# A change to a kernel

A Trainium2 kernel in Tile. Each change is traced through the code before it is run; then its result is given, and at the end why.

## The inputs

From the reference program:

~~~python
kernel_name = 'mk_xattn_ffn_d2_seqx_r4_f62e88'
~~~

The reference program's inputs, by name, type and shape:

~~~text
x: float32 [4, 1024, 256]
ctx_768: float32 [4, 64, 192]
mask_BxS2_bk0: bool [4, 64]
L0_xattn_W_q: float32 [256, 512]
L0_xattn_W_k: float32 [192, 512]
L0_xattn_W_v: float32 [192, 512]
L0_xattn_W_o: float32 [512, 256]
L0_xattn_b_o: float32 [256]
L0_ffn_Wr: float32 [256, 8]
L0_ffn_W1: float32 [8, 256, 1024]
L0_ffn_W2: float32 [8, 1024, 256]
L1_xattn_w_q: float32 [256, 1024]
L1_xattn_w_k: float32 [192, 1024]
L1_xattn_w_v: float32 [192, 1024]
L1_xattn_w_o: float32 [1024, 256]
L1_xattn_b_o: float32 [256]
L1_ffn_Wg: float32 [256, 8]
L1_ffn_W11: float32 [8, 256, 512]
L1_ffn_W12: float32 [8, 256, 512]
L1_ffn_W2: float32 [8, 512, 256]
~~~

## The kernel

This version passes the check below. Parts that the changes do not touch are left out, as marked.

~~~python
from contextlib import nullcontext
import concourse.bass as bass
import concourse.tile as tile
from concourse import mybir
from concourse.bass import ds
from concourse.masks import make_identity
F32 = mybir.dt.float32
F16 = mybir.dt.float16
BF16 = mybir.dt.bfloat16
I32 = mybir.dt.int32
U8 = mybir.dt.uint8
AF = mybir.ActivationFunctionType
ALU = mybir.AluOpType
AX = mybir.AxisListType
PSUM = bass.MemoryType.PSUM
DRAM = bass.MemoryType.DRAM
T = 4096
D = 256
NT = T // 128
E = 8
CAP = 640
HA = 384
MAXT = (2 * T + E * 127) // 128
G = 4
DX = D + 2
DV = D + E
XS = 640 // 128 + 1
RG = 8
WAVES = (2 * RG - E + 1, 2 * RG, 2 * RG, MAXT - 6 * RG + E - 1)
EPS = 1e-5
S_X = 2.0 ** 11
S_R = 2.0 ** 8
S_M = 2.0 ** 10
S_P = 2.0 ** 12
S_V = 2.0 ** 8
S_L = S_P * S_V
S_WR = S_L / S_R
S_A = 2.0 ** 10
# ... lines 39 to 43 left out
NEG = -(2.0 ** 100)
TM = {}
def tm(name, default):
    return TM.get(name, default)
class Net:
    def __init__(self, tc, a, out):
        self.tc, self.nc, self.a, self.out = tc, tc.nc, a, out
    def at(self, t, fn, *args):
        self.ev.append((t, len(self.ev), fn, args))
    def core(self, t, fn, *args):
        def go():
            with self.tc.issue_after(self.tail) if self.tail else nullcontext():
                self.tail = fn(*args).ins
        go.__name__ = fn.__name__
        self.at(t, go)
    def emit(self):
        ev, self.ev = self.ev, []
        for _, _, fn, args in sorted(ev, key=lambda x: x[:2]):
            fn(*args)
    def split(self, hi, lo, src, scale):
        nc = self.nc
        nc.scalar.activation(hi, src, AF.Copy, scale=scale)
        nc.vector.scalar_tensor_tensor(lo, src, scale, hi, ALU.mult, ALU.subtract)
    def mm3(self, out, pairs, first=True, last=True):
        nc = self.nc
        n = len(pairs)
        for i, (ah, al, bh, bl) in enumerate(pairs):
            nc.tensor.matmul(out, ah, bh, start=first and i == 0, stop=False)
            nc.tensor.matmul(out, ah, bl, start=False, stop=False)
            r = nc.tensor.matmul(out, al, bh, start=False, stop=last and i == n - 1)
        return r
    def pmm(self):
        return self.ps.tile([128, 512], F32, name="mm", tag="mm", bufs=3)
    def ptr(self):
        return self.ps.tile([128, 512], F32, name="tr", tag="tr", bufs=3)
    def pacc(self):
        return self.ps.tile([128, DV], F32, name="acc", tag="acc", bufs=2)
    def pair_rows(self, t, i):
        return t[i * 128:(i + 2) * 128, :].rearrange("(k p) d -> p k d", p=128)
    def consts(self, cp):
        nc = self.nc
        t = lambda shape, dt, name: cp.tile(shape, dt, name=name)
# ... lines 86 to 128 left out
    def ctx_setup(self, cp, st):
        nc = self.nc
        cx = st.tile([128, 2, 192], F32, name="cx")
        nc.sync.dma_start(cx, self.a["ctx_768"].rearrange("b k c -> (b k) c").rearrange("(r p) c -> p r c", p=128))
        self.cTh = cp.tile([96, 2, 256], F16, name="cTh")
        self.cTl = cp.tile([96, 2, 256], F16, name="cTl")
# ... lines 135 to 141 left out
    def router_setup(self, cp, st, w, name):
        nc = self.nc
        f = st.tile([128, 2, E], F32, name="wr" + name)
# ... lines 145 to 148 left out
        wr = cp.tile([128, 2, E], F32, name="wrc" + name)
        nc.vector.tensor_tensor(wr, f, ps[:, None, 0:E].to_broadcast([128, 2, E]), ALU.subtract)
        h = cp.tile([128, 2, E], F16, name="wrh" + name)
        l = cp.tile([128, 2, E], F16, name="wrl" + name)
        self.split(h, l, wr, S_WR)
        return wr, h, l
    def block_diagonal(self, st):
        self.bd = {}
        for n in ("kh", "kl", "vh", "vl"):
            t = self.bd[n] = st.tile([128, 4, 4, 2, 64], F16, name="bd" + n)
            self.nc.vector.memset(t[0:64, :, :, 1, :], 0.0)
            self.nc.vector.memset(t[64:128, :, :, 0, :], 0.0)
    def attn_setup(self, st, t0, dt, Mh, Ml, Vh, Vl, wq, wk, wv, wo, bo, wr, H, first=False):
        nc = self.nc
        kv, bd, s = {}, self.bd, {}
        def load():
            for n, w, shape in (("k", wk, [96, 2, 512]), ("q", wq, [128, 2, 512]), ("v", wv, [96, 2, 512]),
                                ("o", wo, [128, 4, 256])):
                f = s["f" + n] = st.tile(shape, F32, name="w" + n, tag="wf", bufs=4)
                nc.sync.dma_start(f, w.rearrange("(c p) n -> p c n", p=shape[0]))
            s["b"] = st.tile([1, DV], F32, name="bo", tag="bo")
            nc.sync.dma_start(s["b"][:, 0:D], bo[None, :])
            s["bc"] = st.tile([128, 2], F32, name="boc", tag="boc")
            nc.sync.dma_start(s["bc"], bo.rearrange("(c p) -> p c", p=128))
        def convert(n):
            for x in "hl":
                s[n + x] = st.tile([96, 2, 512], F16, name="w" + n + x, tag="w" + n + x)
            for c in range(2):
                self.split(s[n + "h"][:, c, :], s[n + "l"][:, c, :], s["f" + n][:, c, :], S_A)
        def convert_o():
            for x in "hl":
                s["o" + x] = st.tile([128, 4, DV], F16, name="wo" + x, tag="wo" + x)
                s["b" + x] = st.tile([1, DV], F16, name="bo" + x, tag="bo" + x)
            for j in (0, 2):
                self.split(s["oh"][:, j:j + 2, 0:D], s["ol"][:, j:j + 2, 0:D], s["fo"][:, j:j + 2, :], S_A)
        def woT(jj):
            if jj == 0:
                s["oT"] = st.tile([128, 4, 2, 128], F32, name="woT", tag="woT")
            ps = self.ptr()
            for j in range(2):
                for c in range(2):
                    nc.tensor.transpose(ps[:, j * 256 + c * 128:j * 256 + c * 128 + 128],
                                        s["fo"][:, 2 * jj + j, c * 128:(c + 1) * 128], self.ident)
            nc.scalar.copy(s["oT"][:, 2 * jj:2 * jj + 2].rearrange("p j c n -> p (j c n)"), ps)
        def wor():
            ps = self.pacc()
            for j in range(4):
                for c in range(2):
                    nc.tensor.matmul(ps[:, j * E:(j + 1) * E], s["oT"][:, j, c, :], wr()[:, c, :],
                                     start=c == 0, stop=c == 1)
            for c in range(2):
                nc.tensor.matmul(ps[0:1, 4 * E:5 * E], s["bc"][:, c:c + 1], wr()[:, c, :], start=c == 0, stop=c == 1)
            self.split(s["oh"][:, :, D:], s["ol"][:, :, D:], ps[:, 0:4 * E].rearrange("p (j e) -> p j e", j=4), S_A)
            nc.vector.tensor_copy(s["b"][:, D:], ps[0:1, 4 * E:5 * E])
            self.split(s["bh"], s["bl"], s["b"], S_V * S_A / 64.0 / H)
        def wqT(jj):
            if jj == 0:
                for x in "hl":
                    s["q" + x] = st.tile([128, 4, 256], F16, name="wq" + x, tag="wq" + x)
            if True:
# ... lines 209 to 214 left out
                mq = st.tile([128, 2], F32, name="mq", tag="mq", bufs=2)
                nc.vector.tensor_reduce(mq, v, AX.X, ALU.add)
                qc = st.tile([128, 2, 256], F32, name="qc", tag="qc")
# ... lines 218 to 237 left out
        def m(j, c, b0):
            ps = self.pmm()
            cs = slice(c * 128, (c + 1) * 128)
            js = slice(j * 128, (j + 1) * 128)
            self.mm3(ps[:, b0 * 128:], [(s["qh"][:, j, cs], s["ql"][:, j, cs], f(bd["kh"][:, j, b0:]), f(bd["kl"][:, j, b0:]))])
            self.split(Mh[:, b0:, c, js], Ml[:, b0:, c, js], ps[:, b0 * 128:].rearrange("p (b n) -> p b n", n=128), sm)
        def m0(c):
            ps = self.pmm()
            cs = slice(c * 128, (c + 1) * 128)
            for j in range(4):
                self.mm3(ps[:, j * 128:(j + 1) * 128],
                         [(s["qh"][:, j, cs], s["ql"][:, j, cs], f(bd["kh"][:, j, 0:1]), f(bd["kl"][:, j, 0:1]))])
            self.split(Mh[:, 0, c, :], Ml[:, 0, c, :], ps, sm)
        def vo_mm(o, j, b, cs):
            f = lambda t: t[:, j, b].rearrange("p h k -> p (h k)")
            self.mm3(o, [(f(bd["vh"]), f(bd["vl"]), s["oh"][:, j, cs], s["ol"][:, j, cs])], last=False)
            nc.tensor.matmul(o, self.row64, s["bh"][:, cs], start=False, stop=False)
            nc.tensor.matmul(o, self.row64, s["bl"][:, cs], start=False, stop=True)
        def vr(j):
            ps = self.pacc()
            for b in range(4):
                vo_mm(ps[:, b * E:(b + 1) * E], j, b, slice(D, DV))
            self.split(Vh[:, :, j, D:], Vl[:, :, j, D:], ps[:, 0:4 * E].rearrange("p (b e) -> p b e", b=4), 1.0 / S_A)
        def vo(b, jj):
            ps = self.pmm()
            for j in range(2):
                vo_mm(ps[:, j * 256:(j + 1) * 256], 2 * jj + j, b, slice(0, D))
            js = slice(2 * jj, 2 * jj + 2)
            self.split(Vh[:, b, js, 0:D], Vl[:, b, js, 0:D], ps.rearrange("p (j n) -> p j n", j=2), 1.0 / S_A)
        at = lambda t, fn, *args: self.at(t0 + t * dt, fn, *args)
# ... lines 268 to 292 left out
    def stats(self, t, xs, mv, then=None):
        nc, s = self.nc, {}
        def stat():
            s["st"] = self.sp.tile([128, 2, 6], F32, name="lnst", tag="lnst", bufs=3)
            for k, x in enumerate(xs()):
                nc.vector.bn_stats(s["st"][:, k, :], x)
        def aggr():
            for k, m in enumerate(mv()):
                nc.vector.bn_aggr(m, s["st"][:, k, :])
            if then:
                then()
        self.at(t, stat)
        self.at(t + 0.4, aggr)
    def var_pair(self, t, xs, var):
        nc = self.nc
        def one(k):
            j = self.sp.tile([128, D], BF16, name="junk", tag="junk", bufs=1)
            nm = self.sp.tile([128, 1], F32, name="lnnm", tag="lnnm", bufs=2)
            nc.scalar.activation(j, xs()[k], AF.Copy, scale=-(D ** -1.5), accum_out=nm)
            nc.scalar.activation(j, xs()[k], AF.Square, scale=D ** -0.5, bias=nm, accum_out=var()[:, k:k + 1])
        self.at(t, one, 0)
        self.at(t + 0.5, one, 1)
    def rstd(self, out, var, scale):
        nc = self.nc
        nc.gpsimd.tensor_scalar(out, var, EPS, scale ** -2, ALU.add, ALU.mult)
        nc.gpsimd.tensor_tensor(out, out, self.mhalf[:, 0:out.shape[-1]], ALU.pow)
    def xT_pair(self, t, xn, out):
        nc, s = self.nc, {}
        def tr():
            s["ps"] = self.ptr()
            v = s["ps"].rearrange("p (c t n) -> p c t n", c=2, t=2)
            for k, x in enumerate(xn()):
                for c in range(2):
                    r = nc.tensor.transpose(v[:, c, k, :], x[:, c * 128:(c + 1) * 128], self.ident)
            return r
        f = lambda t: t.rearrange("p c t n -> p (c t n)")
        def hi():
            s["h"] = self.sp.tile([128, 2, 2, 128], F16, name="xTh", tag="xTh", bufs=4)
            nc.scalar.activation(f(s["h"]), s["ps"], AF.Copy, scale=S_R)
        def lo():
            l = self.sp.tile([128, 2, 2, 128], F16, name="xTl", tag="xTl", bufs=4)
            nc.vector.scalar_tensor_tensor(f(l), s["ps"], S_R, f(s["h"]), ALU.mult, ALU.subtract)
            out(s["h"], l)
# ... lines 336 to 338 left out
    def attn_unit(self, a, t, x, rs, m, bias, acc, first, last, wr=None, lg=None, res=None, cb=None):
        nc, s = self.nc, {}
        flat = lambda t: t.rearrange("p h k -> p (h k)")
        def sim():
            s["sim"] = self.pmm()
            (xh, xl), (Mh, Ml, _, _) = x(), m()
            r = self.mm3(s["sim"], [(xh[:, c, :], xl[:, c, :], Mh[:, c, :], Ml[:, c, :]) for c in range(2)],
                         last=bias is None)
            if bias is not None:
                r = nc.tensor.matmul(s["sim"], self.onesb, bias(), start=False, stop=True)
            return r
        def mx():
            s["e"] = self.sp.tile([128, 8, 64], F32, name="e", tag="e", bufs=self.nbuf)
            nc.scalar.copy(flat(s["e"]), s["sim"])
            s["mx"] = self.sp.tile([128, 8], F32, name="mx", tag="mx", bufs=4)
            nc.vector.tensor_reduce(s["mx"], s["sim"].rearrange("p (h k) -> p h k", h=8), AX.X, ALU.max)
        def sub():
            nc.gpsimd.tensor_tensor(s["e"], s["e"], s["mx"][:, :, None].to_broadcast([128, 8, 64]), ALU.subtract)
        def exp():
            nc.scalar.activation(s["e"], s["e"], AF.Exp, scale=rs())
        def add():
            s["sm"] = self.sp.tile([128, 8], F32, name="sme", tag="sme", bufs=4)
            nc.vector.tensor_reduce(s["sm"], s["e"], AX.X, ALU.add)
            nc.vector.reciprocal(s["sm"], s["sm"])
        def mul():
            nc.gpsimd.tensor_tensor(s["e"], s["e"], s["sm"][:, :, None].to_broadcast([128, 8, 64]), ALU.mult)
        def tr():
            ef = flat(s["e"])
            s["pt"] = self.ptr()
            for j in range(4):
                r = nc.tensor.transpose(s["pt"][:, j * 128:(j + 1) * 128], ef[:, j * 128:(j + 1) * 128], self.ident)
            return r
        def hi():
            s["ph"] = self.sp.tile([128, 512], F16, name="ph", tag="ph", bufs=self.nbuf - 1)
            nc.scalar.activation(s["ph"], s["pt"], AF.Copy, scale=S_P)
        def lo():
            s["pl"] = self.sp.tile([128, 512], F16, name="pl", tag="pl", bufs=self.nbuf - 1)
            nc.vector.scalar_tensor_tensor(s["pl"], s["pt"], S_P, s["ph"], ALU.mult, ALU.subtract)
        def out():
            _, _, Vh, Vl = m()
            js = lambda j: slice(j * 128, (j + 1) * 128)
            mm = [(acc(), s["ph"][:, js(j)], s["pl"][:, js(j)], Vh[:, j, :], Vl[:, j, :]) for j in range(4)]
            if last:
                (xh, xl), (wh, wl) = x(), wr()
                mm[1:1] = [(acc()[:, D:], xh[:, c, :], xl[:, c, :], wh[:, c, :], wl[:, c, :]) for c in range(2)]
            for i, (o, ah, al, bh, bl) in enumerate(mm):
                r = self.mm3(o, [(ah, al, bh, bl)], first=first and i == 0, last=last and i == len(mm) - 1)
            return r
        def evac():
            s["y"] = self.sp.tile([128, D], F32, name="ao", tag="ao", bufs=2)
            if cb:
                nc.scalar.activation(s["y"], acc()[:, 0:D], AF.Identity, scale=1.0 / S_L, bias=cb())
            else:
                nc.scalar.activation(s["y"], acc()[:, 0:D], AF.Copy, scale=1.0 / S_L)
            nc.vector.tensor_copy(lg(), acc()[:, D:])
        def resid():
            nc.gpsimd.tensor_tensor(res(), s["y"], res(), ALU.add)
        for n, dt, fn in (("sim", 0.0, sim), ("mx", 1.5, mx), ("sub", 2.3, sub), ("exp", 3.5, exp), ("add", 4.2, add),
                          ("mul", 5.2, mul), ("tr", 8.9, tr), ("hi", 9.5, hi), ("lo", 10.1, lo), ("out", 13.1, out)):
            (self.core if n in ("sim", "tr", "out") else self.at)(t + tm(a + n, dt), fn)
        if last:
            self.at(t + tm(a + "evac", 14.6), evac)
            self.at(t + tm(a + "resid", 15.0), resid)
    def spread(self, t, dt, gen):
        gen = gen()
        done = [False]
        def step():
            if not done[0]:
                try:
                    next(gen)
                except StopIteration:
                    done[0] = True
        for k in range(70):
            self.at(t + k * dt, step)
        def finish():
            for _ in gen:
                pass
        self.at(t + 70 * dt, finish)
    def first_max(self, r, L, tag, oh=None):
        nc, rp = self.nc, self.rp
        B = [128, RG, E]
        mx = rp.tile([128, RG], F32, name="lmx" + tag, tag="lmx" + tag)
        nc.vector.tensor_reduce(mx, L, AX.X, ALU.max)
        yield
        eq = rp.tile(B, F32, name="eq", tag="eq")
# ... lines 424 to 433 left out
    def prefix(self, oh, carry):
        nc = self.nc
        cnt = self.pacc()[:, 0:RG * E].rearrange("p (t e) -> p t e", e=E)
        nc.tensor.matmul(cnt, self.triu, oh, start=True, stop=False)
        nc.tensor.matmul(cnt, self.ones, carry[:, None, :].to_broadcast([128, RG, E]), start=False, stop=False)
        for k in range(RG - 1):
            n = RG - 1 - k
            nc.tensor.matmul(cnt[:, k + 1:, :], self.ones, oh[:, k:k + 1, :].to_broadcast([128, n, E]),
                             start=False, stop=k == RG - 2)
        return cnt
    def count(self, oh, carry):
        nc = self.nc
        s = self.rp.tile([128, E], F32, name="cs", tag="cs")
        nc.vector.tensor_reduce(s, oh.rearrange("p t e -> p e t"), AX.X, ALU.add)
        nc.vector.tensor_tensor(carry, carry, s, ALU.add)
    def l0_attention(self, t0, P):
        nc, a = self.nc, self.a
        S = [dict() for _ in range(NT)]
        grp, lg = {}, {}
        xs = lambda i: grp[i // G][:, i % G, 0:D]
        mvx = lambda i: grp[i // G][:, i % G, D:DX]
        def load(g):
            grp[g] = self.sp.tile([128, G, DX], F32, name="xg", tag="xg", bufs=5)
            nc.sync.dma_start(grp[g][:, :, 0:D],
                              a["x"][g * G * 128:(g + 1) * G * 128, :].rearrange("(k p) d -> p k d", p=128))
        def var(i):
            if "v" not in S[i]:
                S[i]["v"] = self.sp.tile([128, 2], F32, name="lnv", tag="lnv", bufs=1)
            return S[i]["v"]
        def rs(i):
            r = self.sp.tile([128, 2], F32, name="lnrs", tag="lnrs", bufs=3)
            self.rstd(r, S[i]["v"], 1.0 / (S_R * S_M))
            for k in range(2):
                S[i + k]["rs"] = r[:, k:k + 1]
        def put(i, h, l):
            for k in range(2):
                S[i + k]["xT"] = (h[:, :, k, :], l[:, :, k, :])
        def acc(i):
            if "acc" not in S[i]:
                S[i]["acc"] = self.pacc()
            return S[i]["acc"]
        def store(i):
            nc.sync.dma_start(self.pair_rows(self.X1, i), grp[i // G][:, i % G:i % G + 2, :])
            nc.gpsimd.tensor_copy(self.mv1[:, i:i + 2, :], grp[i // G][:, i % G:i % G + 2, D:DX])
        def lgr(r):
            if r not in lg:
                lg[r] = self.rp.tile([128, RG, E], F32, name="lg", tag="lg", bufs=2)
            return lg[r]
# ... lines 482 to 501 left out
    def l0_route(self, lg, r):
        nc, rp = self.nc, self.rp
        B = [128, RG, E]
        R = dict(rv=rp.tile([128, RG], F32, name="rv", tag="rv"), oh=rp.tile(B, F16, name="oh", tag="oh"))
# ... lines 506 to 509 left out
        t3 = rp.tile(B, F32, name="t3", tag="t3")
        nc.vector.tensor_tensor(t3, cnt, oh, ALU.mult)
        yield
        pos = rp.tile([128, RG], F32, name="pos", tag="pos")
# ... lines 514 to 517 left out
        ge = rp.tile(B5, F32, name="ge5", tag="ge5")
        nc.vector.tensor_tensor(ge, pos[:, :, None].to_broadcast(B5), self.thr, ALU.is_gt)
        yield
        ch = rp.tile([128, RG], F32, name="ch", tag="ch")
        nc.vector.tensor_reduce(ch, ge, AX.X, ALU.add)
        yield
        lf = rp.tile([128, RG], F32, name="lf", tag="lf")
        nc.vector.scalar_tensor_tensor(lf, ch, -128.0, pos, ALU.mult, ALU.add)
        hf = rp.tile([128, RG], F32, name="hf", tag="hf")
# ... lines 527 to 536 left out
        t = lambda n: rp.tile([128, RG], F32, name=n, tag=n)
        rs = t("rs1")
# ... lines 539 to 543 left out
        nc.scalar.activation(lg, lg, AF.Exp, scale=1.0 / S_L)
# ... lines 545 to 568 left out
    def l0_table(self):
        nc = self.nc
        ps = self.pacc()
        for t in range(NT):
            nc.tensor.matmul(ps[:, 0:E * XS], self.olo[:, t, :], self.ohi[:, t, :], start=t == 0, stop=t == NT - 1)
        nc.vector.tensor_scalar(self.gidx, ps[:, 0:E * XS], 2048.0, None, ALU.add)
    def l0_experts(self, t0, P, wp, hp):
        nc, a = self.nc, self.a
        half = (0, HA), (HA, CAP)
        X = [dict() for _ in range(E)]
        def weights(e):
            s = X[e]
            for x in "hl":
                s["w1" + x] = wp.tile([128, 2, 1024], F16, name="w1" + x, tag="w1" + x)
                s["w2" + x] = wp.tile([128, 8, D], F16, name="w2" + x, tag="w2" + x)
            w1 = a["L0_ffn_W1"][e].rearrange("(c p) n -> p c n", p=128)
            w2 = a["L0_ffn_W2"][e].rearrange("(f p) n -> p f n", p=128)
            for c in range(2):
                f = wp.tile([128, 1024], F32, name="wst", tag="wst", bufs=2)
                nc.sync.dma_start(f, w1[:, c, :])
                self.split(s["w1h"][:, c, :], s["w1l"][:, c, :], f, S_W0)
            for c in range(2):
                f = wp.tile([128, 4, D], F32, name="wst", tag="wst", bufs=2)
                nc.sync.dma_start(f, w2[:, 4 * c:4 * c + 4, :])
                self.split(s["w2h"][:, 4 * c:4 * c + 4, :], s["w2l"][:, 4 * c:4 * c + 4, :], f, S_W0)
        def gather(e):
            X[e]["xr"] = []
            for k in range(5):
                xr = hp.tile([128, DX], F32, name="exr", tag="exr", bufs=5)
                nc.gpsimd.indirect_dma_start(
                    out=xr[:, :], out_offset=None, in_=self.X1,
                    in_offset=bass.IndirectOffsetOnAxis(ap=self.gidx[:, e * XS + k:e * XS + k + 1], axis=0))
                X[e]["xr"].append(xr)
        def norm(e):
            for xr in X[e]["xr"]:
                rs = hp.tile([128, 1], F32, name="ers", tag="ers", bufs=5)
                self.rstd(rs, xr[:, D + 1:D + 2], 1.0)
                nc.vector.tensor_scalar(xr[:, 0:D], xr[:, 0:D], xr[:, D:D + 1], rs, ALU.subtract, ALU.mult)
        def xT(e):
            s = X[e]
            s["xh"] = hp.tile([128, 2, CAP], F16, name="exh", tag="exh")
            s["xl"] = hp.tile([128, 2, CAP], F16, name="exl", tag="exl")
# ... lines 611 to 620 left out
        def g1(e, q):
# ... lines 622 to 624 left out
            hh = s["hh", q] = hp.tile([128, 8, HA], F16, name="hh", tag="hh")
            hl = s["hl", q] = hp.tile([128, 8, HA], F16, name="hl", tag="hl")
# ... lines 627 to 633 left out
        def g2(e, q):
            s = X[e]
            lo, hi = half[q]
            for k in range((hi - lo) // 128):
                ks = slice(k * 128, (k + 1) * 128)
                acc = self.pacc()[:, 0:D]
                self.mm3(acc, [(s["hh", q][:, f, ks], s["hl", q][:, f, ks], s["w2h"][:, f, :], s["w2l"][:, f, :])
                               for f in range(8)])
                y = hp.tile([128, DX], F32, name="ey", tag="ey", bufs=2)
                nc.gpsimd.memset(y[:, D:], 0.0)
                nc.scalar.activation(y[:, 0:D], acc, AF.Copy, scale=1.0 / (S_H0 * S_W0))
                r0 = T + (E * HA + e * (CAP - HA) if q else e * HA) + k * 128
                nc.sync.dma_start(self.EO[r0:r0 + 128, :], y)
        order = [(e, q) for e in range(E - 2) for q in range(2)] + [(e, q) for q in range(2) for e in (E - 2, E - 1)]
        t, start = t0, {}
# ... lines 649 to 660 left out
    def l1_attention(self, U, K, vp):
        nc = self.nc
        S = [dict() for _ in range(NT)]
        grp, mv, rg = {}, {}, {}
        NBT = NT // 4
        xs = lambda i: grp[i // 2][:, i % 2, 0:D]
        mvx = lambda i: grp[i // 2][:, i % 2, D:DX]
        def load_mv(b, u):
            t = []
            for n, src, shape in (("m1", self.M1, [128, 2, 512]), ("v1", self.V1, [128, 4, DV])):
                for i in range(2):
                    m = vp.tile(shape, F16, name=n + "hl"[i], tag=n + "hl"[i])
                    nc.sync.dma_start(m.rearrange("p c n -> p (c n)"), src[i, b, u])
                    t.append(m)
            mv[b, u] = t
        def load(g):
            grp[g] = self.sp.tile([128, 2, DX], F32, name="xg", tag="xg", bufs=5)
            nc.sync.dma_start(grp[g], self.pair_rows(self.X1, 2 * g))
        def gather(i):
            y = S[i]["gy"] = self.sp.tile([128, DX], F32, name="gy", tag="gy", bufs=3)
            nc.gpsimd.indirect_dma_start(
                out=y[:, :], out_offset=None, in_=self.EO[0:T + E * HA, :] if (i + 1) * 128 <= HA else self.EO,
                in_offset=bass.IndirectOffsetOnAxis(ap=self.crowi[:, i:i + 1], axis=0))
        def combine(i):
            nc.vector.scalar_tensor_tensor(xs(i), S[i]["gy"][:, 0:D], self.cfac[:, i:i + 1], xs(i), ALU.mult, ALU.add)
        def var(i):
            if "v" not in S[i]:
                S[i]["v"] = self.sp.tile([128, 2], F32, name="lnv", tag="lnv", bufs=1)
            return S[i]["v"]
        def rs(i):
            r = self.sp.tile([128, 2], F32, name="lnrs", tag="lnrs", bufs=3)
            self.rstd(r, S[i]["v"], 1.0 / (S_R * S_M))
            for k in range(2):
                S[i + k]["rs"] = r[:, k:k + 1]
        def put(i, h, l):
            for k in range(2):
                S[i + k]["xT"] = (h[:, :, k, :], l[:, :, k, :])
        def acc(i):
            if "acc" not in S[i]:
                S[i]["acc"] = self.pacc()
            return S[i]["acc"]
        def rgr(r):
            if r not in rg:
                rg[r] = self.rp.tile([128, RG, E], F32, name="lg", tag="lg", bufs=2)
            return rg[r]
        def store(i):
            dst = self.out[i * 128:(i + 2) * 128, :]
            nc.sync.dma_start(self.pair_rows(self.XN2, i)[:, :, 0:DX], grp[i // 2])
            nc.sync.dma_start(dst.rearrange("(k p) d -> p k d", p=128), grp[i // 2][:, :, 0:D])
            self.rstd(self.rs3[:, i:i + 2], grp[i // 2][:, :, D + 1], 1.0)
        def route(r):
            gates = self.rp.tile([128, RG, E], F32, name="gates", tag="gates")
            yield from self.l1_route(rgr(r), r, gates)
            nc.sync.dma_start(
                self.XN2[r * RG * 128:(r + 1) * RG * 128, DX:].rearrange("(k p) d -> p k d", p=128), gates)
        self.routed = []
        for i in range(NT):
# ... lines 718 to 724 left out
            if i % 2 == 0:
                self.at(t - 20, load, i // 2)
                self.xT_pair(t + tm("1xT", -4.0), lambda i=i: [xs(i), xs(i + 1)], lambda h, l, i=i: put(i, h, l))
                self.var_pair(t + tm("1var", -4.0), lambda i=i: [xs(i), xs(i + 1)], lambda i=i: var(i))
                self.at(t + tm("1rs", -1.0), rs, i)
            for u in range(2):
                self.attn_unit("1" if 2 * i + u < K else "2", t + u * P, lambda i=i: S[i]["xT"], lambda i=i: S[i]["rs"], lambda b=b, u=u: mv[b, u],
                               None, lambda i=i: acc(i), u == 0, u == 1, lambda: self.Wr1[1:],
                               lambda i=i: rgr(i // RG)[:, i % RG, :], lambda i=i: xs(i),
                               lambda i=i: self.cadd[:, i:i + 1])
            if i % 2 == 1:
                j = i - 1
                w = t + P + tm("1st", 16.0)
                self.stats(w, lambda j=j: [xs(j), xs(j + 1)], lambda j=j: [mvx(j), mvx(j + 1)], lambda j=j: store(j))
            if i % RG == RG - 1:
                edge = i == NT - 1
                dt = 0.1 if edge else tm("1rdt", 0.3)
                self.spread(w + 1 - 1.8 * edge, dt, lambda r=i // RG: route(r))
                self.routed.append(w + 1.2 - 1.8 * edge + 70 * dt)
    def l1_route(self, lg, r, gates):
        nc, rp = self.nc, self.rp
        B, B2 = [128, RG, E], [128, 2, RG, E]
        bc = lambda t: t[:, :, None].to_broadcast(B)
        oh2 = rp.tile(B2, F16, name="oh2", tag="oh2")
        rv2 = rp.tile([128, 2, RG], F32, name="rv2", tag="rv2")
        R = dict(oh=oh2[:, 0], rv=rv2[:, 0, :])
        yield from self.first_max(R, lg, "a")
        mx = R["mx"]
        l2 = rp.tile(B, F32, name="l2", tag="l2")
        nc.vector.scalar_tensor_tensor(l2, oh2[:, 0], NEG, lg, ALU.mult, ALU.add)
        yield
        R = dict(oh=oh2[:, 1], rv=rv2[:, 1, :])
        yield from self.first_max(R, l2, "b")
        oh = rp.tile(B, F16, name="oh12", tag="oh12")
        nc.vector.tensor_tensor(oh, oh2[:, 0], oh2[:, 1], ALU.add)
# ... lines 760 to 762 left out
        t3 = rp.tile(B2, F32, name="t3", tag="t3")
        nc.vector.tensor_tensor(t3, cnt[:, None, :, :].to_broadcast(B2), oh2, ALU.mult)
        yield
        pos = rp.tile([128, 2, RG], F32, name="pos", tag="pos")
# ... lines 767 to 769 left out
        si = rp.tile([128, 2, RG], I32, name="si", tag="si")
        nc.vector.tensor_scalar(si, pos, -1.0, None, ALU.add)
        yield
        hi = rp.tile([128, 2, RG], I32, name="shi", tag="shi")
        nc.vector.tensor_scalar(hi, si, 7, None, ALU.arith_shift_right)
        lo = rp.tile([128, 2, RG], I32, name="slo", tag="slo")
        nc.vector.tensor_scalar(lo, si, 127, None, ALU.bitwise_and)
        yield
        hf = rp.tile([128, 2, RG], F32, name="hf", tag="hf")
        nc.vector.scalar_tensor_tensor(hf, rv2, -float(T // 128), hi, ALU.mult, ALU.add)
        lf = rp.tile([128, 2, RG], F32, name="lf", tag="lf")
# ... lines 781 to 783 left out
        g.tensor_tensor(lg, lg, bc(mx), ALU.subtract)
        g.tensor_tensor(lg, lg, bc(self.rs3[:, r * RG:(r + 1) * RG]), ALU.mult)
        yield
        nc.scalar.activation(lg, lg, AF.Exp, scale=1.0 / S_L)
        yield
        sm = rp.tile([128, RG], F32, name="pm", tag="pm")
        nc.vector.tensor_reduce(sm, lg, AX.X, ALU.add)
        yield
        nc.vector.reciprocal(sm, sm)
        yield
        g.tensor_tensor(lg, lg, bc(sm), ALU.mult)
        t4 = rp.tile(B, F32, name="t4", tag="t4")
        g.tensor_tensor(t4, lg, oh, ALU.mult)
        yield
        nc.vector.tensor_reduce(sm, t4, AX.X, ALU.add)
# ... lines 799 to 801 left out
        yield
        g.tensor_tensor(gates, t4, bc(sm), ALU.mult)
        yield
        acc = self.pacc()[:, 0:256]
        n = 0
        for k in range(RG):
            t = r * RG + k
            for i in range(2):
                ol = rp.tile([128, 128], F16, name="ol", tag="ol", bufs=4)
                nc.vector.tensor_scalar(ol, self.iota[:, 0:128], lf[:, i, k:k + 1], self.tokv1[:, t:t + 1],
                                        ALU.is_equal, ALU.mult)
                oi = rp.tile([128, 256], F16, name="oi", tag="oi", bufs=4)
                nc.vector.tensor_scalar(oi, self.iota_m, hf[:, i, k:k + 1], None, ALU.is_equal)
                nc.tensor.matmul(acc, ol, oi, start=n == 0, stop=n == 2 * RG - 1)
                n += 1
                yield
        nc.vector.tensor_tensor(self.tab1, self.tab1, acc, ALU.add)
    def l1_counts(self, rp, add):
        nc = self.nc
        ps = self.pacc()
        nc.tensor.matmul(ps[:, 0:E], self.ones, self.carry1, start=True, stop=True)
        ci = rp.tile([128, E], I32, name="ci", tag="ci")
        nc.vector.tensor_scalar(ci, ps[:, 0:E], float(add), None, ALU.add)
        nc.vector.tensor_scalar(ci, ci, 7, None, ALU.arith_shift_right)
        nt = rp.tile([128, E], F32, name="nt", tag="nt")
        nc.vector.tensor_copy(nt, ci)
        return nt
    def l1_plan(self, rp, n, nt, done, name, plan):
        nc, kp = self.nc, self.kp
        B = [128, n, E]
        end = rp.tile([128, E], F32, name="end", tag="end")
        nc.vector.tensor_tensor_scan(end, self.one8, nt, 0.0, ALU.mult, ALU.add)
        adj = rp.tile([128, E], F32, name="adj", tag="adj")
# ... lines 835 to 839 left out
        ge = rp.tile(B, F32, name="ge", tag="ge")
        nc.vector.tensor_tensor(ge, it[:, :, None].to_broadcast(B), end[:, None, :].to_broadcast(B), ALU.is_ge)
        et = rp.tile([128, n], F32, name="et", tag="et")
        nc.vector.tensor_reduce(et, ge, AX.X, ALU.add)
        nc.vector.tensor_scalar(et, et, float(E - 1), None, ALU.min)
        etab = kp.tile([128, n], I32, name="etab" + name)
        nc.vector.tensor_copy(etab, et)
        ohE = kp.tile(B, F32, name="ohE" + name)
# ... lines 848 to 850 left out
        c = rp.tile([128, n], F32, name="c", tag="c")
# ... lines 852 to 856 left out
        t16 = rp.tile([128, 256], F16, name="t16", tag="t16")
        nc.vector.tensor_copy(t16, pt[:, 0:256])
        ps = self.pacc()
        for h in range(2):
            sel = rp.tile([128, n], F16, name="sel", tag="sel", bufs=2)
            nc.vector.tensor_scalar(sel, c, self.iota_p[:, h:h + 1], None, ALU.is_equal)
            nc.tensor.matmul(ps[:, 0:n], t16[:, h * 128:(h + 1) * 128], sel, start=h == 0, stop=h == 1)
        v = rp.tile([128, n], F32, name="v", tag="v")
        nc.vector.tensor_copy(v, ps[:, 0:n])
        occ = rp.tile([128, n], F32, name="occ", tag="occ")
        nc.vector.tensor_scalar(occ, v, 0.0, None, ALU.is_equal)
        g0 = rp.tile([128, n], F32, name="g0", tag="g0")
        nc.vector.tensor_scalar(g0, v, 0.0, None, ALU.is_gt)
        nc.vector.tensor_tensor(v, v, g0, ALU.subtract)
        pad = rp.tile([128, 1], F32, name="pad", tag="pad")
        nc.vector.tensor_scalar(pad, self.iota_p[:, 0:1], float(T - 2048), None, ALU.add)
        nc.vector.scalar_tensor_tensor(v, occ, pad[:, 0:1], v, ALU.mult, ALU.add)
        sidx = kp.tile([128, n], I32, name="sidx" + name)
        nc.vector.tensor_scalar(sidx, v, 2048.0, None, ALU.add)
        plan.update(etab=etab, sidx=sidx, ohE=ohE, end=end)
    def plan(self, w, plan):
        nc, n, last = self.nc, WAVES[w], w == len(WAVES) - 1
# ... lines 879 to 882 left out
        if not last:
            d = self.rp.tile([128, E], F32, name="dn", tag="dn")
# ... lines 885 to 889 left out
            else:
                self.done = self.kp.tile([128, E], F32, name="done")
                nc.vector.tensor_copy(self.done, d)
    def l1_weights(self, st, e):
        nc, a, W = self.nc, self.a, self.W
        for n, w in (("1", a["L1_ffn_W11"]), ("2", a["L1_ffn_W12"])):
            f = st.tile([128, 2, 512], F32, name="lst", tag="wst", bufs=2)
            nc.sync.dma_start(f, w[e].rearrange("(c p) n -> p c n", p=128))
            self.split(W[n + "h"][:, e], W[n + "l"][:, e], f, S_W1)
        f = st.tile([128, 4, 256], F32, name="lst", tag="wst", bufs=2)
        nc.sync.dma_start(f, a["L1_ffn_W2"][e].rearrange("(j p) n -> p j n", p=128))
        self.split(W["oh"][:, e], W["ol"][:, e], f, S_W1)
    def l1_experts(self, times, hp, plan, src, out, deep=0):
        nc, W = self.nc, self.W
        n = len(times)
        S = [dict() for _ in range(n)]
        last = {}
        def reg(t):
            ld = lambda: nc.tensor.value_load(plan["etab"][0:1, t:t + 1], min_val=0, max_val=E - 1)
            if t - 3 in last:
                with self.tc.issue_after(last[t - 3].ins):
                    S[t]["e"] = ld()
            else:
                S[t]["e"] = ld()
        def w(t, k, i):
            return W[k][:, ds(S[t]["e"], 1), i, :].rearrange("p a n -> p (a n)")
        def gather(t):
            s = S[t]
            s["xr"] = hp().tile([128, DX + E], F32, name="gx", tag="gx", bufs=3 + deep)
            nc.gpsimd.indirect_dma_start(
                out=s["xr"][:, :], out_offset=None, in_=src,
                in_offset=bass.IndirectOffsetOnAxis(ap=plan["sidx"][:, t:t + 1], axis=0))
        def rstd(t):
            S[t]["rs"] = hp().tile([128, 1], F32, name="grs", tag="grs", bufs=3)
            self.rstd(S[t]["rs"], S[t]["xr"][:, D + 1:DX], 1.0)
        def norm(t):
            x = S[t]["xr"]
            nc.vector.tensor_scalar(x[:, 0:D], x[:, 0:D], x[:, D:D + 1], S[t]["rs"], ALU.subtract, ALU.mult)
        def xT(t):
            s = S[t]
            s["ps"] = self.ptr()
            for c in range(2):
                r = nc.tensor.transpose(s["ps"][:, c * 128:(c + 1) * 128], s["xr"][:, c * 128:(c + 1) * 128], self.ident)
            return r
        def xhi(t):
            s = S[t]
            s["xh"] = hp().tile([128, 256], F16, name="gxh", tag="gxh", bufs=3 + deep)
            nc.scalar.activation(s["xh"], s["ps"][:, 0:256], AF.Copy, scale=S_X)
        def xlo(t):
            s = S[t]
            s["xl"] = hp().tile([128, 256], F16, name="gxl", tag="gxl", bufs=3 + deep)
            nc.vector.scalar_tensor_tensor(s["xl"], s["ps"][:, 0:256], S_X, s["xh"], ALU.mult, ALU.subtract)
        def gate(t):
            s = S[t]
            s["g"] = hp().tile([128, 1], F32, name="gt", tag="gt", bufs=4)
            g8 = hp().tile([128, E], F32, name="g8", tag="g8", bufs=4)
            nc.vector.tensor_tensor(g8, s["xr"][:, DX:], plan["ohE"][:, t, :], ALU.mult)
            nc.vector.tensor_reduce(s["g"], g8, AX.X, ALU.add)
        js = lambda j: slice(j * 128, (j + 1) * 128)
        sc = 1.0 / (S_X * S_W1)
        def gv(t, k):
            s = S[t]
            s[k] = self.pmm()
            return self.mm3(s[k], [(s["xh"][:, js(c)], s["xl"][:, js(c)], w(t, k + "h", c), w(t, k + "l", c))
                                   for c in range(2)])
        def silu(t):
            s = S[t]
            s["s"] = hp().tile([128, 512], F32, name="gs", tag="gs", bufs=1 + deep)
            nc.scalar.activation(s["s"], s["1"], AF.Silu, scale=sc)
        def mul(t):
            s = S[t]
            s["h"] = hp().tile([128, 512], F32, name="gh", tag="gh", bufs=2 + deep)
            nc.vector.scalar_tensor_tensor(s["h"], s["2"], sc, s["s"], ALU.mult, ALU.mult)
        def hT(t):
            s = S[t]
            s["pt"] = self.ptr()
            for j in range(4):
                r = nc.tensor.transpose(s["pt"][:, js(j)], s["h"][:, js(j)], self.ident)
            return r
        def hhi(t):
            s = S[t]
            s["hh"] = hp().tile([128, 512], F16, name="ghh", tag="ghh", bufs=2 + deep)
            nc.scalar.activation(s["hh"], s["pt"], AF.Copy, scale=S_H1)
        def hlo(t):
            s = S[t]
            s["hl"] = hp().tile([128, 512], F16, name="ghl", tag="ghl", bufs=2 + deep)
            nc.vector.scalar_tensor_tensor(s["hl"], s["pt"], S_H1, s["hh"], ALU.mult, ALU.subtract)
        def g2(t):
            s = S[t]
            s["acc"] = self.pacc()[:, 0:D]
            last[t] = self.mm3(s["acc"], [(s["hh"][:, js(j)], s["hl"][:, js(j)], w(t, "oh", j), w(t, "ol", j))
                                          for j in range(4)])
            return last[t]
        def scatter(t):
            s = S[t]
            y = hp().tile([128, D], F32, name="gyo", tag="gyo", bufs=2 + deep)
            nc.vector.tensor_scalar(y, s["acc"], s["g"][:, 0:1], 1.0 / (S_H1 * S_W1), ALU.mult, ALU.mult)
            nc.gpsimd.indirect_dma_start(
                out=out, out_offset=bass.IndirectOffsetOnAxis(ap=plan["sidx"][:, t:t + 1], axis=0),
                in_=y[:, :], in_offset=None, compute_op=ALU.add)
# ... lines 990 to 997 left out
    def build(self, upto=9):
# ... lines 999 to 1001 left out
        def pool(name, bufs=1, side=None, **kw):
            pools.append(tc.alloc_tile_pool(name=name, bufs=bufs, side=side, **kw))
            return pools[-1]
        def free(*ps):
            for p in ps:
                pools.remove(p)
                p.release()
# ... lines 1009 to 1012 left out
    def phases(self, upto, pool, free):
# ... lines 1014 to 1016 left out
        self.EO = dp.tile([T + E * CAP, DX], F32, name="EO")
        self.X1 = self.EO[0:T, :]
        self.XN2 = dp.tile([T + 128, DX + E], F32, name="XN2")
        self.M1 = dp.tile([2, 4, 2, 128, 1024], F16, name="M1")
        self.V1 = dp.tile([2, 4, 2, 128, 4 * DV], F16, name="V1")
        self.ps = pool("ps", space=PSUM)
        kp = self.kp = pool("const", side="left", **sb)
        mv = pool("mv", 1, side="right", **sb)
        st = pool("stp", side="right", **sb)
        self.sp = pool("at0", side="left", **sb)
        self.rp = pool("rt0", side="left", **sb)
        mvt = lambda: (mv.tile([128, 4, 2, 512], F16, name="mh", tag="mh"),
                       mv.tile([128, 4, 2, 512], F16, name="ml", tag="ml"),
                       mv.tile([128, 4, 4, DV], F16, name="vh", tag="vh"),
                       mv.tile([128, 4, 4, DV], F16, name="vl", tag="vl"))
        self.Mh, self.Ml, self.Vh, self.Vl = mvt()
        self.consts(kp)
        self.block_diagonal(st)
        self.attn_setup(st, 0, tm("0sd", 18.0), self.Mh, self.Ml, self.Vh, self.Vl, a["L0_xattn_W_q"], a["L0_xattn_W_k"],
                        a["L0_xattn_W_v"], a["L0_xattn_W_o"], a["L0_xattn_b_o"], lambda: self.Wr0[0], 8, True)
        self.at(-11, self.ctx_setup, kp, st)
        def small():
            self.Wr0 = self.router_setup(kp, st, a["L0_ffn_Wr"], "0")
            self.Wr1 = self.router_setup(kp, st, a["L1_ffn_Wg"], "1")
            m8 = kp.tile([1, 4, 64], U8, name="m8")
            nc.scalar.dma_start(m8, a["mask_BxS2_bk0"][None, :, :])
            mb = kp.tile([1, 4, 64], F32, name="mb")
            nc.gpsimd.tensor_scalar(mb, m8, -NEG, NEG, ALU.mult, ALU.add)
            self.mbias = kp.tile([1, 4, 512], BF16, name="mbias")
            nc.gpsimd.tensor_copy(self.mbias.rearrange("o b (h k) -> o b h k", h=8),
                                  mb[:, :, None, :].to_broadcast([1, 4, 8, 64]))
            for n in ("carry0", "carry1"):
                setattr(self, n, kp.tile([128, E], F16, name=n))
                nc.vector.memset(getattr(self, n), 0.0)
            self.tab1 = kp.tile([128, 256], F32, name="tab1")
            nc.vector.memset(self.tab1, 0.0)
            self.crowi = kp.tile([128, NT], I32, name="crowi")
            self.cfac = kp.tile([128, NT], F32, name="cfac")
            self.cadd = kp.tile([128, NT], F32, name="cadd")
            self.mv1 = kp.tile([128, NT, 2], F32, name="mv1")
            self.rs3 = kp.tile([128, NT], F32, name="rs3")
            self.gidx = kp.tile([128, E * XS], I32, name="gidx")
            zz = st.tile([128, DX + E], F32, name="zz")
            nc.gpsimd.memset(zz, 0.0)
            nc.scalar.dma_start(self.XN2[T:, :], zz)
            nc.scalar.dma_start(self.out[T:, :], zz[:, 0:D])
        self.at(-5, small)
        self.olo = self.rp.tile([128, NT, 128], F16, name="olo", bufs=1)
        self.ohi = self.rp.tile([128, NT, E * XS], F16, name="ohi", bufs=1)
# ... lines 1066 to 1068 left out
        self.l0_table()
        free(self.rp, self.sp)
        if upto < 2:
            return
        wp = pool("w0", 2, side="left", **sb)
        hp = pool("h0", 2, side="left", **sb)
        self.l0_experts(tm("0et", 22.0), tm("0eP", 26.0), wp, hp)
        def spill(u, t):
            for i in range(2):
                nc.sync.dma_start(self.M1[i, :, u].rearrange("b p n -> p b n"), t[i].rearrange("p b c n -> p b (c n)"))
                nc.sync.dma_start(self.V1[i, :, u].rearrange("b p n -> p b n"),
                                  t[2 + i].rearrange("p b j n -> p b (j n)"))
        for u in range(2):
# ... lines 1082 to 1087 left out
        def walloc():
            free(st, mv)
            w1 = pool("w1", side="right", **sb)
            self.W = W = {}
            for n in "12":
                for x in "hl":
                    W[n + x] = w1.tile([128, E, 2, 512], F16, name="w" + n + x)
            for x in "hl":
                W["o" + x] = w1.tile([128, E, 4, 256], F16, name="wo" + x)
# ... lines 1097 to 1105 left out
        self.rp = pool("rt1", side="left", **sb)
        vp = pool("vp1", 3, side="left", **sb)
        self.sp = pool("at1", side="left", **sb)
        self.nbuf = 3
        K = [int(tm(f"K{w}", 2 * RG * (w + 1) + (12, 7, 7)[w])) for w in range(3)] + [2 * NT]
# ... lines 1111 to 1120 left out
        for w in range(3):
            t, e = max(U[K[w]] + tm("ee", 0.0), self.routed[w] + 15.5), U[K[w + 1]] + tm("ee", 0.0) if w < 2 else end
            P = (e - t) / n[w]
# ... lines 1124 to 1130 left out
        def switch_pools():
            free(self.sp, vp)
            lp.append(pool("h2", 2, side="left", **sb))
# ... lines 1134 to 1138 left out
_INS = ["x", "ctx_768", "mask_BxS2_bk0", "L0_xattn_W_q", "L0_xattn_W_k", "L0_xattn_W_v", "L0_xattn_W_o",
        "L0_xattn_b_o", "L0_ffn_Wr", "L0_ffn_W1", "L0_ffn_W2", "L1_xattn_w_q", "L1_xattn_w_k", "L1_xattn_w_v",
        "L1_xattn_w_o", "L1_xattn_b_o", "L1_ffn_Wg", "L1_ffn_W11", "L1_ffn_W12", "L1_ffn_W2"]
def kernel(**inputs):
# ... lines 1143 to 1147 left out
    for name in _INS:
# ... lines 1149 to 1152 left out
        a[name] = nc.dram_tensor("in_" + name, v.shape, mybir.dt.from_np(v.dtype), kind="ExternalInput").ap()
    out = nc.dram_tensor("out_0", (T + 128, D), F32, kind="ExternalOutput").ap()
# ... lines 1155 to 1159 left out
~~~

## The check

Each version is built for the chip and then run in the instruction-level simulator with its race detector on. The run must end, and the outputs must be finite and agree with the reference within bounds. A version can fail by a data race, a semaphore race, a deadlock, NaN or inf, wrong values, a read of memory that it has not written, or a refusal by the build. The simulator fills memory that was never written with NaN and refuses most reads of bytes that still belong to an earlier tile. Tile gives a tile its slot at its first write; tiles of one tag take their slots in the order in which the code first writes them, while other ready work may be reordered; a deadlock over slots is found when the kernel is built.

## Change 1, to the kernel above

~~~diff
--- before.py
+++ after.py
@@ -336,7 +336,7 @@
         self.core(t, tr)
         self.at(t + 0.7, hi)
         self.at(t + 1.3, lo)
-    def attn_unit(self, a, t, x, rs, m, bias, acc, first, last, wr=None, lg=None, res=None, cb=None):
+    def attn_unit(self, a, t, x, rs, m, bias, acc, first, last, wr=None, lg=None, res=None, fused=False):
         nc, s = self.nc, {}
         flat = lambda t: t.rearrange("p h k -> p (h k)")
         def sim():
@@ -385,10 +385,10 @@
                 r = self.mm3(o, [(ah, al, bh, bl)], first=first and i == 0, last=last and i == len(mm) - 1)
             return r
         def evac():
-            s["y"] = self.sp.tile([128, D], F32, name="ao", tag="ao", bufs=2)
-            if cb:
-                nc.scalar.activation(s["y"], acc()[:, 0:D], AF.Identity, scale=1.0 / S_L, bias=cb())
+            if fused:
+                nc.vector.scalar_tensor_tensor(res(), acc()[:, 0:D], 1.0 / S_L, res(), ALU.mult, ALU.add)
             else:
+                s["y"] = self.sp.tile([128, D], F32, name="ao", tag="ao", bufs=2)
                 nc.scalar.activation(s["y"], acc()[:, 0:D], AF.Copy, scale=1.0 / S_L)
             nc.vector.tensor_copy(lg(), acc()[:, D:])
         def resid():
@@ -398,7 +398,8 @@
             (self.core if n in ("sim", "tr", "out") else self.at)(t + tm(a + n, dt), fn)
         if last:
             self.at(t + tm(a + "evac", 14.6), evac)
-            self.at(t + tm(a + "resid", 15.0), resid)
+            if not fused:
+                self.at(t + tm(a + "resid", 15.0), resid)
     def spread(self, t, dt, gen):
         gen = gen()
         done = [False]
@@ -661,10 +662,14 @@
     def l1_attention(self, U, K, vp):
         nc = self.nc
         S = [dict() for _ in range(NT)]
-        grp, mv, rg = {}, {}, {}
+        grp, mv, rg, mg = {}, {}, {}, {}
         NBT = NT // 4
         xs = lambda i: grp[i // 2][:, i % 2, 0:D]
-        mvx = lambda i: grp[i // 2][:, i % 2, D:DX]
+        mvx = lambda i: mvg(i // RG)[:, i % RG, 0:2]
+        def mvg(r):
+            if r not in mg:
+                mg[r] = self.rp.tile([128, RG, 2 + E], F32, name="mg", tag="mg", bufs=2)
+            return mg[r]
         def load_mv(b, u):
             t = []
             for n, src, shape in (("m1", self.M1, [128, 2, 512]), ("v1", self.V1, [128, 4, DV])):
@@ -682,7 +687,9 @@
                 out=y[:, :], out_offset=None, in_=self.EO[0:T + E * HA, :] if (i + 1) * 128 <= HA else self.EO,
                 in_offset=bass.IndirectOffsetOnAxis(ap=self.crowi[:, i:i + 1], axis=0))
         def combine(i):
-            nc.vector.scalar_tensor_tensor(xs(i), S[i]["gy"][:, 0:D], self.cfac[:, i:i + 1], xs(i), ALU.mult, ALU.add)
+            y = S[i]["gy"][:, 0:D]
+            nc.scalar.activation(y, y, AF.Identity, scale=self.cfac[:, i:i + 1], bias=self.cadd[:, i:i + 1])
+            nc.vector.tensor_tensor(xs(i), xs(i), y, ALU.add)
         def var(i):
             if "v" not in S[i]:
                 S[i]["v"] = self.sp.tile([128, 2], F32, name="lnv", tag="lnv", bufs=1)
@@ -705,14 +712,14 @@
             return rg[r]
         def store(i):
             dst = self.out[i * 128:(i + 2) * 128, :]
-            nc.sync.dma_start(self.pair_rows(self.XN2, i)[:, :, 0:DX], grp[i // 2])
+            nc.sync.dma_start(self.pair_rows(self.XN2, i)[:, :, 0:D], grp[i // 2][:, :, 0:D])
             nc.sync.dma_start(dst.rearrange("(k p) d -> p k d", p=128), grp[i // 2][:, :, 0:D])
-            self.rstd(self.rs3[:, i:i + 2], grp[i // 2][:, :, D + 1], 1.0)
         def route(r):
-            gates = self.rp.tile([128, RG, E], F32, name="gates", tag="gates")
-            yield from self.l1_route(rgr(r), r, gates)
+            rs = self.rp.tile([128, RG], F32, name="rs3", tag="rs3")
+            self.rstd(rs, mvg(r)[:, :, 1], 1.0)
+            yield from self.l1_route(rgr(r), r, rs, mvg(r)[:, :, 2:])
             nc.sync.dma_start(
-                self.XN2[r * RG * 128:(r + 1) * RG * 128, DX:].rearrange("(k p) d -> p k d", p=128), gates)
+                self.XN2[r * RG * 128:(r + 1) * RG * 128, D:].rearrange("(k p) d -> p k d", p=128), mvg(r))
         self.routed = []
         for i in range(NT):
             t, P = U(2 * i), U(2 * i + 1) - U(2 * i)
@@ -731,7 +738,7 @@
                 self.attn_unit("1" if 2 * i + u < K else "2", t + u * P, lambda i=i: S[i]["xT"], lambda i=i: S[i]["rs"], lambda b=b, u=u: mv[b, u],
                                None, lambda i=i: acc(i), u == 0, u == 1, lambda: self.Wr1[1:],
                                lambda i=i: rgr(i // RG)[:, i % RG, :], lambda i=i: xs(i),
-                               lambda i=i: self.cadd[:, i:i + 1])
+                               True)
             if i % 2 == 1:
                 j = i - 1
                 w = t + P + tm("1st", 16.0)
@@ -741,7 +748,7 @@
                 dt = 0.1 if edge else tm("1rdt", 0.3)
                 self.spread(w + 1 - 1.8 * edge, dt, lambda r=i // RG: route(r))
                 self.routed.append(w + 1.2 - 1.8 * edge + 70 * dt)
-    def l1_route(self, lg, r, gates):
+    def l1_route(self, lg, r, rs, gates):
         nc, rp = self.nc, self.rp
         B, B2 = [128, RG, E], [128, 2, RG, E]
         bc = lambda t: t[:, :, None].to_broadcast(B)
@@ -782,7 +789,7 @@
         yield
         g = nc.gpsimd
         g.tensor_tensor(lg, lg, bc(mx), ALU.subtract)
-        g.tensor_tensor(lg, lg, bc(self.rs3[:, r * RG:(r + 1) * RG]), ALU.mult)
+        g.tensor_tensor(lg, lg, bc(rs), ALU.mult)
         yield
         nc.scalar.activation(lg, lg, AF.Exp, scale=1.0 / S_L)
         yield
@@ -1054,7 +1061,6 @@
             self.cfac = kp.tile([128, NT], F32, name="cfac")
             self.cadd = kp.tile([128, NT], F32, name="cadd")
             self.mv1 = kp.tile([128, NT, 2], F32, name="mv1")
-            self.rs3 = kp.tile([128, NT], F32, name="rs3")
             self.gidx = kp.tile([128, E * XS], I32, name="gidx")
             zz = st.tile([128, DX + E], F32, name="zz")
             nc.gpsimd.memset(zz, 0.0)
~~~

### Trace

1. Hunks in order.
- `attn_unit` signature: `cb` becomes `fused`.
- `evac`: with `fused`, one VectorE `scalar_tensor_tensor` reads PSUM `acc` and SBUF `res()` and writes `res()`; tag `ao` is used only without `fused`.
- The `resid` event is skipped when fused.
- `l1_attention`: new `mg` tiles [128, 8, 10] F32, tag `mg`, bufs 2; `mvx(i)` points at columns 0:2 of row `i % 8`.
- `combine`: a ScalarE Identity in place on `gy`, scale `cfac`, bias `cadd`, then a VectorE add into `xs(i)`.
- `store`: XN2 receives columns 0:D only; the per-pair `rstd` into `rs3` goes.
- `route`: new tile `rs3` [128, 8]; `rstd` over `mvg(r)[:, :, 1]`; gates land in `mvg(r)[:, :, 2:]`; one DMA writes XN2 columns D onwards.
- The `attn_unit` call passes `True`; `l1_route` takes `rs`; the constant tile `rs3` is removed.

2. Is the fused `evac` legal? Its operands are `acc()[:, 0:D]` (PSUM, [128, 256]), immediate 1/S_L, and `res()` (SBUF, [128, 256]). The Trainium skill's PSUM page permits at most one tensor input from PSUM on a VectorE instruction, and here there is exactly one. The output is the same address range as in1, element for element, with no shift. The `tensor_copy(lg(), acc()[:, D:])` follows on VectorE, so both remaining readers of `acc` are ordinary tracked accesses before the slot goes back. The removed `resid` read `s["y"]`, which no longer exists on this path. Closed.

3. Is `combine` the same arithmetic? Before, `x + gy*cfac` at combine and `+ cadd` at `evac`. Now both come at combine, so the final residual is equal. In between, `var_pair` and `xT_pair` see x shifted by a per-token constant. `var_pair` subtracts the mean through `bias=nm`, which removes the shift. The router weights are centred by `nc.vector.tensor_tensor(wr, f, ps..., ALU.subtract)`; the centring of M rests on partly omitted `wqT`, where `mq` is formed by a reduction. The writers of `cadd` are in omitted `l0_route` lines, so its size is not settled here. The ACTIVATE computes `func(scale * in + bias)` with [128,1] pointer operands allowed, so the form is legal. No failure follows from the printed lines.

4. Who writes XN2 now? `store` writes columns 0:256 for 256 rows. `route` writes `D:`, which is DX+E-D = 2+8 = 10 columns, and `mvg(r)` is [128, 8, 10]. Rows `r*1024` to `(r+1)*1024` in `(k p)` order give k = 8, matching tile index `i % 8`. Gates enter by `g.tensor_tensor(gates, t4, bc(sm), ALU.mult)` on a [128, 8, 8] strided view. Shapes close. The unused statistics columns of `grp` are no longer read here.

5. Does `rstd` find its operands? `self.mhalf[:, 0:8]` is needed; the width of `mhalf` is among omitted lines, so nothing is concluded from it. The gpsimd operands are SBUF tiles.

6. Is the variance column complete when `rstd` reads it? The old `rs3` was formed inside `store`, directly after both `bn_aggr`. The new read sits at the top of `route`, before its first `yield`, so it runs in the first `next(gen)`. The events are emitted by `sorted(ev, key=lambda x: x[:2])`, so times decide the trace order.
- `stats(w, ...)` puts `stat` at w and `aggr` at `t + 0.4`, that is w+0.4.
- `spread(w + 1 - 1.8 * edge, dt, ...)` puts step 0 at that time.
For r = 0 (i = 7, edge false): step 0 at w+1.0, after `aggr` for pair 6,7 at w+0.4. All eight rows of `mg[0]` are written. The middle case r = 2 (i = 23) is the same.

7. The last trip, r = 3, i = 31, `edge` true: step 0 at w + 1 - 1.8 = w-0.8. With w = t+P+16.0, this is t+P+15.2. The fused `evac` of tile 31 is at t+P+14.6, so the logits are present. But `stat` for the pair 30,31 is at t+P+16.0 and `aggr` at t+P+16.4. The call `self.rstd(rs, mvg(r)[:, :, 1], 1.0)` is therefore traced 1.2 time units before `bn_aggr` writes rows 6 and 7 of `mg[3]`.

8. Could Tile reorder this into safety? Dependencies follow access history in trace order. The read comes first, so the later `bn_aggr` is a write after a read and is held behind it. No schedule puts the write before the read. `TM = {}` leaves "1st" at 16.0, so the offsets stand.

9. What is in those bytes? `mg` has two buffers, first written in order `mg[0]` to `mg[3]`, so `mg[3]` takes a slot used by an earlier `mg` tile. Its first write is the aggregate of pair 24,25; pairs 26,27 and 28,29 follow. Column 1 of rows 6 and 7 has not been written by `mg[3]` when gpsimd reads it. Those bytes still hold the earlier tile's variance for its rows 6 and 7. The check refuses such a read.

10. Why did the earlier form not meet this? `rs3` was read only at the `g.tensor_tensor(lg, lg, bc(self.rs3...` line, well into `l1_route` after many yields at 0.1 apiece, whereas `aggr` and `store` occur 12 steps in. The exact yield count is partly omitted, but the passing kernel's late read is what left room for the edge offset. The new code moved the read to step 0.

11. Is there another trouble spot? Growth is 2*320 B for `mg` and a small `rs3`, against the removed `gates`, the constant `rs3` and the two `ao` buffers that the fused path no longer takes; too small to sum. Slot release of `mg[1]` waits for route 1's DMA, whose emission ends at the latest at `finish`, about 21 units after its start; no cycle is visible, since route 1 does not need `mg[3]`.

12. Weighing: the combine shift and `mhalf` width stay unsettled but show no printed fault. The read of rows 6 and 7 of `mg[3]` ahead of their `bn_aggr` is fixed by trace order on every schedule. The forecast is a refusal in simulation: a read of bytes that still belong to an earlier tile, in the first step of the last route.

Verdict before the run: it reads memory that it has not written, or goes out of bounds (chance of passing: 4 in 100).

### Result

The version read memory that it had not written, or went out of bounds.

~~~text
RuntimeError: Attempt to read data for sbuf tensor mg_12240 (id: 1742) accessed memory that's potentially conflicting with
  - mg_8439 (line 671, 
~~~

## Trying a fix

Steps 6 to 9 found this: `mg_12240` is likely `mg[3]`, and `mg_8439`, from line 671, the earlier `mg` tile of its slot; the message is cut after that. The repair must trace `rstd` after the last `bn_aggr`, as at the old use of `rs3`.

~~~diff
--- before.py
+++ after.py
@@ -716,7 +716,5 @@
             nc.sync.dma_start(dst.rearrange("(k p) d -> p k d", p=128), grp[i // 2][:, :, 0:D])
         def route(r):
-            rs = self.rp.tile([128, RG], F32, name="rs3", tag="rs3")
-            self.rstd(rs, mvg(r)[:, :, 1], 1.0)
-            yield from self.l1_route(rgr(r), r, rs, mvg(r)[:, :, 2:])
+            yield from self.l1_route(rgr(r), r, mvg(r)[:, :, 1], mvg(r)[:, :, 2:])
             nc.sync.dma_start(
                 self.XN2[r * RG * 128:(r + 1) * RG * 128, D:].rearrange("(k p) d -> p k d", p=128), mvg(r))
@@ -749,5 +747,5 @@
                 self.spread(w + 1 - 1.8 * edge, dt, lambda r=i // RG: route(r))
                 self.routed.append(w + 1.2 - 1.8 * edge + 70 * dt)
-    def l1_route(self, lg, r, rs, gates):
+    def l1_route(self, lg, r, var, gates):
         nc, rp = self.nc, self.rp
         B, B2 = [128, RG, E], [128, 2, RG, E]
@@ -790,4 +788,6 @@
         g = nc.gpsimd
         g.tensor_tensor(lg, lg, bc(mx), ALU.subtract)
+        rs = rp.tile([128, RG], F32, name="rs3", tag="rs3")
+        self.rstd(rs, var, 1.0)
         g.tensor_tensor(lg, lg, bc(rs), ALU.mult)
         yield
~~~

The passing kernel read `rs3` at this very event, after `store` had written it in the event of the last `bn_aggr`. So all eight variances of `mg[3]` are now written first. No tile is added, and the gates touch only columns 2 to 9. What remains is a fault that the early stop may have hidden, such as `cadd` in `combine` or the shifted x, whose left-out lines cannot be checked. Chance of passing: 86 in 100.

The patched version passed the check.

The pass confirms that reading the variance at the old use of `rs3` is late enough for the last group. It also shows that `combine` with `cadd`, which the forecast left open, stays within the check's bounds; the patched version was not run on a chip. The patch cures the fault without adding order beyond the data's own, and keeps the shared `mg` tile and single DMA. It gives up the early start of `rstd`. No other printed place shows the slip.

## Why change 1 failed

The deciding rule is that a read must be traced after the write whose value it needs; where its tile has not yet written those bytes at all, the check refuses most such reads, this one among them. In the kernel before the change, `store` formed `rs3` in the same event as `bn_aggr`, and the read came late in `l1_route`, behind yields that are partly left out. A chip would be harmed: the code gives the last two token tiles stale variances in the gates' exponent (not run).

The trace in hindsight. Steps 6 to 9 decided it, and recounted they hold. Step 4's "The unused statistics columns of `grp` are no longer read here" holds as far as printed: `load` still fills all DX columns, but no printed line reads the last two. Step 3 left the centring of M and the size of `cadd` open, and step 5 the width of `mhalf`; these rested on left-out lines. The pass of the patched version settles that `combine` and `mhalf` stay within the check.

To carry over. When a per-pair computation is gathered into one call at the head of a generator, compare the time of the generator's first step with the last writer's event for every trip, the `edge` trip with its own offset included.
